# A change to a kernel

A Trainium2 kernel in raw Bass. Each change is traced through the code before it is run; then its result is given, and at the end why.

## The inputs

From the reference program:

~~~python
kernel_name = 'mk_seq_preln_d4_jaxref_r8_3aa8cc'
~~~

The reference program's inputs, by name, type and shape:

~~~text
L0_attn_x: float32 [2, 1024, 128]
L0_attn_gamma_in: float32 [128]
L0_attn_Wq: float32 [128, 1024]
L0_attn_Wk: float32 [128, 1024]
L0_attn_Wv: float32 [128, 1024]
L0_attn_gnn_w: float32 [2, 64, 64]
L0_attn_gnn_b: float32 [2, 64]
L0_attn_lin_w: float32 [64, 64]
L0_attn_lin_b: float32 [64]
L0_attn_Wo: float32 [1024, 128]
L0_attn_gamma_out: float32 [128]
L0_ffn_W1: float32 [128, 512]
L0_ffn_b1: float32 [512]
L0_ffn_quantum_phases: float32 [512]
L0_ffn_quantum_weights_real: float32 [512]
L0_ffn_quantum_weights_imag: float32 [512]
L0_ffn_W2: float32 [512, 128]
L0_ffn_b2: float32 [128]
L1_attn_w_qkv: float32 [192, 128]
L1_attn_w_out: float32 [128, 64]
L1_attn_b_out: float32 [128]
L1_ffn_Wg: float32 [128, 8]
L1_ffn_bg: float32 [8]
L1_ffn_W1: float32 [8, 128, 128]
L1_ffn_b1: float32 [8, 128]
L1_ffn_W2: float32 [8, 128, 128]
L1_ffn_b2: float32 [8, 128]
L2_attn_wg_w: float32 [128, 128]
L2_attn_wg_b: float32 [128]
L2_attn_wq_w: float32 [128, 128]
L2_attn_wq_b: float32 [128]
L2_attn_wk_w: float32 [128, 128]
L2_attn_wk_b: float32 [128]
L2_attn_wv_w: float32 [128, 128]
L2_attn_wv_b: float32 [128]
L2_attn_out_w: float32 [128, 128]
L2_attn_out_b: float32 [128]
L2_ffn_router_w: float32 [8, 128]
L2_ffn_wg: float32 [8, 128, 512]
L2_ffn_wu: float32 [8, 128, 512]
L2_ffn_wd: float32 [8, 512, 128]
L3_attn_W_in: float32 [128, 512]
L3_attn_conv_w: float32 [256, 4]
L3_attn_conv_b: float32 [256]
L3_attn_W_x: float32 [256, 40]
L3_attn_W_dt: float32 [8, 256]
L3_attn_b_dt: float32 [256]
L3_attn_A_log: float32 [256, 16]
L3_attn_D: float32 [256]
L3_attn_W_out: float32 [256, 128]
L3_ffn_gate_w: float32 [8, 128]
L3_ffn_gate_b: float32 [8]
L3_ffn_expert_bias: float32 [8]
L3_ffn_w1: float32 [8, 128, 512]
L3_ffn_b1: float32 [8, 512]
L3_ffn_w2: float32 [8, 512, 128]
L3_ffn_b2: float32 [8, 128]
~~~

## The kernel

This version passes the check below. Parts that the changes do not touch are left out, as marked.

~~~python
from contextlib import ExitStack
import concourse.bass as bass
from concourse import mybir
ALU = mybir.AluOpType
ACT = mybir.ActivationFunctionType
F32 = mybir.dt.float32
F32R = mybir.dt.float32r
BF16 = mybir.dt.bfloat16
I32 = mybir.dt.int32
AX_X = mybir.AxisListType.X
P = 128
NB = 2
SEQ = 1024
TOK = NB * SEQ
TT = TOK // P
ST = SEQ // P
EPS = 1e-5
class Count:
    def __init__(self, sem, start=0):
        self.sem = sem
        self.n = start
    def mark(self, ins, by=1):
        ins.then_inc(self.sem, by)
        self.n = self.n + by
    def then_wait(self, eng, ins):
        self.mark(ins)
        eng.wait_ge(self.sem, self.n)
# ... lines 28 to 32 left out
def ln_stats(dve, step, work, src, tiles, waits=None):
# ... lines 34 to 56 left out
def scope(nc, ctx, name):
    used = []
    def clear():
        nc.clear_and_free_semaphores(used)
        nc.all_engine_barrier()
    ctx.callback(clear)
    def sb(n, shape, dt=F32):
        return ctx.enter_context(nc.sbuf_tensor(f"{name}_{n}", shape, dt))
    def pb(n, shape, dt=F32):
        return ctx.enter_context(nc.psum_tensor(f"{name}_{n}", shape, dt))
    def sem(n):
        used.append(nc.alloc_semaphore(f"{name}_{n}"))
        return used[-1]
    return sb, pb, sem
def prenorm(nc, name, x, xnT, ident, rounds=1, gamma=None, xn_keep=None):
    with ExitStack() as ctx:
        sb, pb, sem = scope(nc, ctx, name)
        xn = xn_keep if xn_keep is not None else sb("xn", [P, TT, P])
        work = ln_work(sb, name, TT)
        bank = [pb(f"turned{n}", [P, 4, P]) for n in range(4)]
        step_done, ve_ready, root_ready = sem("step"), sem("ve_ready"), sem("root_ready")
        xn_ready, turned_ready, kept = sem("xn_ready"), sem("turned_ready"), sem("kept")
        block = ctx.enter_context(nc.Block(no_gpsimd_drain=True))
# ... lines 80 to 97 left out
        def _(act):
            for r in range(rounds):
                act.wait_ge(ve_ready, r + 1)
                act.activation(work["sd"][:, :], work["ve"][:, :], ACT.Sqrt).then_inc(root_ready, 1)
            for g in range(4):
                act.wait_ge(turned_ready, g + 1)
                act.activation(xnT[:, g * 512:(g + 1) * 512], bank[g][:, :, :].rearrange("p a b -> p (a b)"),
                               ACT.Copy, scale=1.0 if gamma is None else gamma).then_inc(kept, 1)
        @block.tensor
        def _(pe):
            for g in range(4):
                for j in range(4):
                    pe.wait_ge(xn_ready, 4 * g + j + 1)
                    mm = pe.transpose(bank[g][:, j, :], xn[:, 4 * g + j, :], ident[:, :])
                mm.then_inc(turned_ready, 1)
HEADS, DH = 16, 64
PAIRS = HEADS // 2
SCALE0 = DH ** -0.5
def l0_attention(nc, d, x, xnT, ident, const):
    with ExitStack() as ctx:
        sb, pb, sem = scope(nc, ctx, "l0a")
# ... lines 119 to 133 left out
        E = sb("E", [P, 2, 36 * P])
# ... lines 135 to 146 left out
        OT = sb("OT", [P, PAIRS, SEQ])
# ... lines 148 to 153 left out
        Y = sb("Y", [P, ST, P])
# ... lines 155 to 160 left out
        const_in, w_in, pool_step = sem("const_in"), sem("w_in"), sem("pool_step")
# ... lines 162 to 176 left out
        dve_step, dve_out, y_ready, y_kept = sem("dve_step"), sem("dve_out"), sem("y_ready"), sem("y_kept")
# ... lines 178 to 190 left out
        block = ctx.enter_context(nc.Block(no_gpsimd_drain=True))
# ... lines 192 to 664 left out
            def keep_out(n, pair, c):
                dve.wait_ge(ot_ready, n * 2 - (1 - c))
                flat = OT[:, :, :].rearrange("p a b -> p (a b)")
                if isinstance(pair, int):
                    dst = OT[:, pair - 1, c * 512:(c + 1) * 512]
                else:
                    dst = flat[:, bass.ds(pair * SEQ + (c * 512 - SEQ), 512)]
                dve.tensor_scalar(dst, prod[:, :], linb[:, :], None, ALU.add).then_inc(ot_kept, 1)
# ... lines 673 to 728 left out
def l0_ffn(nc, d, x, xnT):
    F = d["f0_w1"].shape[1]
    FC = F // P
    with ExitStack() as ctx:
        sb, pb, sem = scope(nc, ctx, "l0f")
        w1, w2 = sb("w1", [P, F]), sb("w2", [P, FC, P])
        vec = sb("vec", [P, 4, FC])
        b2 = sb("b2", [P, P])
# ... lines 737 to 739 left out
        hid = [pb(f"hid{n}", [P, 512]) for n in range(2)]
        outp = [pb(f"outp{n}", [P, 4, P]) for n in range(2)]
        w_in, bias_added = sem("w_in"), sem("bias_added")
        hid_ready, hid_kept, y_ready, sine_done = sem("hid_ready"), sem("hid_kept"), sem("y_ready"), sem("sine_done")
        q_ready, act_ready, out_ready, out_kept = sem("q_ready"), sem("act_ready"), sem("out_ready"), sem("out_kept")
        dve_step, angle_ready, trig_ready = sem("dve_step"), sem("angle_ready"), sem("trig_ready")
        items = [(g, c) for g in range(4) for c in range(FC)]
        block = ctx.enter_context(nc.Block(no_gpsimd_drain=True))
        @block.sync
        def _(sp):
            for dst, src in ((w1, d["f0_w1"]), (vec, d["f0_vec"]), (w2, d["f0_w2"]), (b2, d["f0_b2"].partition_broadcast(P))):
                sp.dma_start(dst[:], src).then_inc(w_in, 16)
        @block.gpsimd
        def _(pool):
            pool.wait_ge(w_in, 64)
            pool.tensor_tensor(x[:, :, :], x[:, :, :], b2[:, :].unsqueeze(1).broadcast_to([P, TT, P]),
                               ALU.add).then_inc(bias_added, 1)
# ... lines 757 to 824 left out
            def down(g):
                if g >= 2:
                    pe.wait_ge(out_kept, g - 1)
                for c in range(FC):
                    pe.wait_ge(act_ready, FC * g + c + 1)
                    for t in range(4):
                        mm = pe.matmul(outp[g % 2][:, t, :], a[:, g % 2, c, t * P:(t + 1) * P], w2[:, c, :],
                                       start=(c == 0 and t == 0), stop=(c == FC - 1), skip_group_check=True)
                mm.then_inc(out_ready, 1)
# ... lines 834 to 841 left out
def l1_attention(nc, d, x, xnT, ident):
    DI = d["a1_out"].shape[0]
    scale = DI ** -0.5
    with ExitStack() as ctx:
        sb, pb, sem = scope(nc, ctx, "l1a")
# ... lines 847 to 850 left out
        E = sb("E", [P, 2, 36 * P])
# ... lines 852 to 857 left out
        w_in, pool_step, dve_step, bf_ready = sem("w_in"), sem("pool_step"), sem("dve_step"), sem("bf_ready")
# ... lines 859 to 869 left out
        block = ctx.enter_context(nc.Block(no_gpsimd_drain=True))
        @block.sync
        def _(sp):
            for dst, src in ((wqkv[:, :], d["a1_qkv"]), (maskf[:, :], d["cmask"]), (wout[0:DI, :], d["a1_out"]),
                             (wout[DI:2 * DI, :], d["a1_out"]), (bout[:, :], d["a1_bout"].partition_broadcast(P))):
                sp.dma_start(dst, src).then_inc(w_in, 16)
        @block.gpsimd
        def _(pool):
            pool.memset(V1[:, :, :, DI:DI + 1], 1.0).then_inc(pool_step, 1)
            pool.wait_ge(pool_step, 1)
            pool.memset(ka[DI:DI + 1, :, :], 1.0).then_inc(pool_step, 1)
            pool.wait_ge(pool_step, 2)
            pool.wait_ge(w_in, 80)
            pool.tensor_tensor(x[:, :, :], x[:, :, :], bout[:, :].unsqueeze(1).broadcast_to([P, TT, P]),
                               ALU.add).then_inc(pool_step, 1)
            for b in range(2):
                for jt in range(ST):
                    pool.wait_ge(exp_done, ST * b + jt + 1)
                    tile = e_tile(b, jt, jt)
                    pool.affine_select(out=tile, in_=tile, compare_op=ALU.is_ge, fill=0.0, base=0,
                                       pattern=[[1, P]], channel_multiplier=-1).then_inc(masked, 1)
# ... lines 891 to 1026 left out
NE = 8
def first_best(dve, step, pick, score, best, rank, prio, shape):
    step.then_wait(dve, dve.tensor_reduce(best, score, AX_X, ALU.max))
    step.then_wait(dve, dve.tensor_tensor(rank, score, spread(best, shape), ALU.is_ge))
    step.then_wait(dve, dve.tensor_tensor(rank, rank, prio, ALU.mult))
    step.then_wait(dve, dve.tensor_reduce(best, rank, AX_X, ALU.max))
    step.then_wait(dve, dve.tensor_tensor(pick, rank, spread(best, shape), ALU.is_equal))
# ... lines 1034 to 1036 left out
        sb, pb, sem = scope(nc, ctx, name)
        wg, b2 = sb("wg", [P, NE]), sb("b2", [NE, P])
        bias = [sb(f"bias{n}", [P, NE]) for n in range(len(bkeys))]
        prio = sb("prio", [P, NE])
        score, rank, best = sb("score", [P, TT, NE]), sb("rank", [P, TT, NE]), sb("best", [P, TT])
        pickT = sb("pickT", [NE, TT, P])
        lg = pb("lg", [P, TT, NE])
        pt = [pb(f"pt{n}", [NE, 4, P]) for n in range(2)]
        bb = [pb(f"bb{n}", [P, 4, P]) for n in range(2)]
        w_in, lg_ready, dve_step, pick_ready = sem("w_in"), sem("lg_ready"), sem("dve_step"), sem("pick_ready")
        pt_ready, pt_kept, bb_ready, bb_added = sem("pt_ready"), sem("pt_kept"), sem("bb_ready"), sem("bb_added")
        block = ctx.enter_context(nc.Block(no_gpsimd_drain=True))
        NW = 16 * (3 + len(bkeys))
        @block.sync
        def _(sp):
            sp.dma_start(wg[:, :], d[wkey]).then_inc(w_in, 16)
            sp.dma_start(b2[:, :], d[b2key]).then_inc(w_in, 16)
            sp.dma_start(prio[:, :], d["prio"].partition_broadcast(P)).then_inc(w_in, 16)
            for t, k in zip(bias, bkeys):
                sp.dma_start(t[:, :], d[k].partition_broadcast(P)).then_inc(w_in, 16)
# ... lines 1057 to 1076 left out
        def _(act):
            for g in range(4):
                act.wait_ge(pt_ready, g + 1)
                act.activation(pickT[:, 4 * g:4 * g + 4, :], pt[g % 2][:, :, :], ACT.Copy).then_inc(pt_kept, 1)
# ... lines 1081 to 1097 left out
def experts_dense(nc, name, kind, d, keys, x, xnT, cw):
    upkeys, b1key, downkey = keys
    NU = len(upkeys)
    F = d[upkeys[0]].shape[1]
    FC = F // P
    with ExitStack() as ctx:
        sb, pb, sem = scope(nc, ctx, name)
        up = [[sb(f"up{j}_{u}", [P, F]) for u in range(NU)] for j in range(2)]
        down = [sb(f"down{j}", [P, FC, P]) for j in range(2)]
        b1 = [sb(f"b1_{j}", [P, FC]) for j in range(2)]
        a = sb("a", [P, 2, FC, 512])
        gate = sb("gate", [P, 2, 512])
        hid = [pb(f"hid{n}", [P, 512]) for n in range(2 * NU)]
        outp = [pb(f"outp{n}", [P, 4, P]) for n in range(2)]
        w_in = [sem("w_in0"), sem("w_in1")]
        hid_ready, gate_done, act_ready = sem("hid_ready"), sem("gate_done"), sem("act_ready")
        out_ready, out_added = sem("out_ready"), sem("out_added")
        per_w = 16 * (NU + 1 + (b1key is not None))
        func = {"gelu": ACT.Gelu, "relu": ACT.Relu, "silu": ACT.Silu}[kind]
        block = ctx.enter_context(nc.Block(no_gpsimd_drain=True))
        @block.sync
        def _(sp):
            def load(e, j):
                for u, k in enumerate(upkeys):
                    sp.dma_start(up[j][u][:, :], d[k][bass.ds(e * P, P), :]).then_inc(w_in[j], 16)
                sp.dma_start(down[j][:, :, :].rearrange("p a b -> p (a b)"), d[downkey][bass.ds(e * P, P), :]).then_inc(w_in[j], 16)
                if b1key is not None:
                    sp.dma_start(b1[j][:, :], d[b1key][bass.ds(e * P, P), :]).then_inc(w_in[j], 16)
            load(0, 0)
            load(1, 1)
            with sp.Fori(0, NE // 2 - 1) as i:
                for j in range(2):
                    sp.wait_ge(out_ready, i * 8 + 4 * (j + 1))
                    load(i * 2 + 2 + j, j)
# ... lines 1132 to 1206 left out
def l2_attention(nc, d, x, xnT, ident):
    NH = 16
    W = 3 * P + 1
    with ExitStack() as ctx:
        sb, pb, sem = scope(nc, ctx, "l2a")
# ... lines 1212 to 1219 left out
        O, OT = sb("O", [P, TT, P]), sb("OT", [P, TT, P])
# ... lines 1221 to 1223 left out
        outp = [pb(f"outp{n}", [P, 4, P]) for n in range(2)]
# ... lines 1225 to 1229 left out
        ot_ready, ot_kept, out_ready, out_added = sem("ot_ready"), sem("ot_kept"), sem("out_ready"), sem("out_added")
        dve_step = sem("dve_step")
        block = ctx.enter_context(nc.Block(no_gpsimd_drain=True))
        @block.sync
        def _(sp):
            for dst, src in ((wkgv, d["a2_wkgv"]), (bkgv, d["a2_bkgv"].partition_broadcast(P)), (wq, d["a2_wq"]),
                             (bq, d["a2_bq"]), (heads, d["heads"]), (wo, d["a2_wo"]), (bo, d["a2_bo"].partition_broadcast(P))):
                sp.dma_start(dst[:], src).then_inc(w_in, 16)
        @block.gpsimd
        def _(pool):
            pool.memset(KGV[:, :, 3 * P:W], 1.0).then_inc(one_set, 1)
            pool.wait_ge(w_in, 7 * 16)
            pool.tensor_tensor(x[:, :, :], x[:, :, :], bo[:, :].unsqueeze(1).broadcast_to([P, TT, P]),
                               ALU.add).then_inc(bo_added, 1)
# ... lines 1244 to 1362 left out
SLOTS = NE * CAP
SJ = SLOTS // P
ROW = P + 2
YROWS = 2 * TOK + SLOTS
def l2_moe(nc, d, x, xnT, ident, norm):
    with ExitStack() as ctx:
        sb, pb, sem = scope(nc, ctx, "moe")
        XR = [sb(f"XR{k}", [P, TT, ROW]) for k in range(2)]
        XS = sb("XS", [P, SJ, ROW])
        idx = sb("idx", [P, 2, TT], I32)
        W = {n: sb("W" + n, [P, NE, 512]) for n in ("g", "u", "d")}
        slots = nc.dram_tensor("moe_slots", (SLOTS + 2 * TOK, ROW), F32, kind="Internal").ap()
        Y = nc.dram_tensor("moe_Y", (YROWS, P), F32, kind="Internal").ap()
        w_in, slots_set, y_set = sem("w_in"), sem("slots_set"), sem("y_set")
# ... lines 1377 to 1379 left out
def route_slots(nc, d, xnT, ident, XR, XS, idx, W, slots, Y, w_in, slots_set, y_set):
    R = P // NE
    DIGITS = 8
    with ExitStack() as ctx:
        sb, pb, sem = scope(nc, ctx, "rt")
        wr, prio = sb("wr", [P, NE]), sb("prio", [P, NE])
# ... lines 1386 to 1388 left out
        prob, rank = sb("prob", [P, TT, NE]), sb("rank", [P, TT, NE])
        picks = sb("picks", [P, 2, TT, NE])
        chosen = sb("chosen", [P, TT, NE])
        best, tot = sb("best", [P, TT]), sb("tot", [P, TT])
        wide = sb("wide", [P, TT, P])
        WR, keep, eq, cum = (sb(n, [P, TOK]) for n in ("WR", "keep", "eq", "cum"))
# ... lines 1395 to 1397 left out
        tokid, dump, base = sb("tokid", [P, TT]), sb("dump", [P, 2, TT]), sb("base", [P, NE])
        kept2, prod2 = sb("kept2", [P, 2, TT, NE]), sb("prod2", [P, 2, TT, NE])
        place, slotf, live = sb("place", [P, 2, TT]), sb("slotf", [P, 2, TT]), sb("live", [P, 2, TT])
        posc = sb("posc", [P, TT, NE])
        lg = pb("lg", [P, TT, NE])
# ... lines 1403 to 1405 left out
        c_in, lg_ready, exp_in, exp_done, wide_ready = (sem(n) for n in ("c_in", "lg_ready", "exp_in", "exp_done", "wide_ready"))
        wt_ready, wr_kept, flag_ready, votes_ready = sem("wt_ready"), sem("wr_kept"), sem("flag_ready"), sem("votes_ready")
        wk_ready, wp_ready, pk_ready, pp_ready = sem("wk_ready"), sem("wp_ready"), sem("pk_ready"), sem("pp_ready")
        dve_step, pool_step = sem("dve_step"), sem("pool_step")
        blank_ready, ids_made = sem("blank_ready"), sem("ids_made")
        block = ctx.enter_context(nc.Block(no_gpsimd_drain=True))
        @block.sync
        def _(sp):
# ... lines 1414 to 1424 left out
            rows = slots[0:SLOTS, :].rearrange("(j p) w -> p j w", p=P)
# ... lines 1426 to 1429 left out
        def _(pool):
# ... lines 1431 to 1434 left out
            step.mark(pool.iota(tokid[:, :], pattern=[[P, TT]], base=0, channel_multiplier=1,
                                allow_small_or_imprecise_dtypes=True))
            step.mark(pool.iota(dump[:, :], pattern=[[P, 2 * TT]], base=SLOTS + 1, channel_multiplier=1,
                                allow_small_or_imprecise_dtypes=True))
            step.mark(pool.iota(base[:, :], pattern=[[CAP, NE]], base=0, channel_multiplier=0,
                                allow_small_or_imprecise_dtypes=True))
# ... lines 1441 to 1443 left out
            pool.iota(XS[:, :, P + 1], pattern=[[P, SJ]], base=2 * TOK, channel_multiplier=1,
                      allow_small_or_imprecise_dtypes=True).then_inc(blank_ready, 1)
# ... lines 1446 to 1470 left out
        def _(act):
            act.wait_ge(exp_in, 1)
            act.activation(prob[:, :, :], prob[:, :, :], ACT.Exp).then_inc(exp_done, 1)
            for g in range(4):
                act.wait_ge(wt_ready, g + 1)
                act.activation(WR[:, g * 512:(g + 1) * 512], wt[g][:, :], ACT.Copy).then_inc(wr_kept, 1)
        @block.vector
        def _(dve):
            step = Count(dve_step)
            shape = [P, TT, NE]
# ... lines 1481 to 1522 left out
            both = [P, 2, TT, NE]
# ... lines 1524 to 1542 left out
def expert_slots(nc, x, ident, XR, XS, idx, W, slots, Y, w_in, slots_set, y_set):
    FC = 4
    with ExitStack() as ctx:
        sb, pb, sem = scope(nc, ctx, "e2")
        XT = sb("XT", [P, SLOTS])
        a = sb("a", [P, 2, FC, CAP])
        gate = sb("gate", [P, 2, CAP])
        eo = sb("eo", [P, SJ, P])
        home = sb("home", [P, SJ], I32)
        back = sb("back", [P, 2, TT, P])
        hid = [pb(f"hid{n}", [P, 512]) for n in range(4)]
        outp = [pb(f"outp{n}", [P, 4, P]) for n in range(4)]
        put, turned, turn_kept, home_set = sem("put"), sem("turned"), sem("turn_kept"), sem("home_set")
        hid_ready, gate_done, act_ready = sem("hid_ready"), sem("gate_done"), sem("act_ready")
        out_ready, down_done, out_kept, sent, added = sem("out_ready"), sem("down_done"), sem("out_kept"), sem("sent"), sem("added")
        rows_in = [sem(f"rows_in{g}") for g in range(SJ // 4)]
        back_in = [sem(f"back_in{g}") for g in range(4)]
        block = ctx.enter_context(nc.Block(no_gpsimd_drain=True))
# ... lines 1561 to 1565 left out
        def _(pool):
            for t in range(TT):
                for k in range(2):
                    pool.indirect_dma_start(slots, bass.IndirectOffsetOnAxis(ap=idx[:, k, t:t + 1], axis=0),
                                            XR[k][:, t, :], None).then_inc(put, 16)
            for j in range(SJ):
                if j == 0:
                    pool.wait_ge(home_set, 1)
                pool.wait_ge(out_kept, j + 1)
                pool.indirect_dma_start(Y, bass.IndirectOffsetOnAxis(ap=home[:, j:j + 1], axis=0),
                                        eo[:, j, :], None).then_inc(sent, 16)
        @block.sync
        def _(sp):
            sp.wait_ge(put, 16 * 2 * TT)
            for g in range(SJ // 4):
                rows = slots[g * 512:(g + 1) * 512, :].rearrange("(j p) w -> p j w", p=P)
                sp.dma_start(XS[:, 4 * g:4 * g + 4, :], rows).then_inc(rows_in[g], 16)
            sp.wait_ge(sent, 16 * SJ)
            for g in range(4):
                for k in range(2):
                    y = Y[k * TOK + g * 512:k * TOK + (g + 1) * 512, :].rearrange("(t p) w -> p t w", p=P)
                    sp.dma_start(back[:, k, 4 * g:4 * g + 4, :], y).then_inc(back_in[g], 16)
        @block.tensor
        def _(pe):
            for g in range(SJ // 4):
                pe.wait_ge(rows_in[g], 16)
                if g >= 4:
                    pe.wait_ge(turn_kept, g - 3)
                for t in range(4):
                    mm = pe.transpose(outp[g % 4][:, t, :], XS[:, 4 * g + t, 0:P], ident[:, :])
                mm.then_inc(turned, 1)
            pe.wait_ge(w_in, 16 * 3 * NE)
            pe.wait_ge(turn_kept, SJ // 4)
            def up(e):
                for c in range(FC):
                    n = e * FC + c
                    wait(pe, act_ready, n - 1)
                    cols = slice(e * CAP, (e + 1) * CAP)
                    pe.matmul(hid[n % 2 * 2][:, 0:CAP], W["g"][:, e, c * P:(c + 1) * P], XT[:, cols], start=True, stop=True)
                    pe.matmul(hid[n % 2 * 2 + 1][:, 0:CAP], W["u"][:, e, c * P:(c + 1) * P], XT[:, cols],
                              start=True, stop=True).then_inc(hid_ready, 1)
            def down(e):
                pe.wait_ge(act_ready, (e + 1) * FC)
                for j, s0, s1 in tiles_of(e):
                    if s0 == j * P and j >= 4:
                        pe.wait_ge(out_kept, j - 3)
                    r = slice(s0 - j * P, s1 - j * P)
                    for c in range(FC):
                        mm = pe.matmul(outp[j % 4][r, 0, :], a[:, e % 2, c, s0 - e * CAP:s1 - e * CAP],
                                       W["d"][:, e, c * P:(c + 1) * P], start=(c == 0), stop=(c == FC - 1),
                                       skip_group_check=True)
                    if s1 == (j + 1) * P:
                        mm.then_inc(out_ready, 1)
                if s1 < (j + 1) * P:
                    mm.then_inc(down_done, 1)
            for e in range(NE):
                up(e)
                if e:
                    down(e - 1)
            down(NE - 1)
        @block.scalar
        def _(act):
            for g in range(SJ // 4):
                act.wait_ge(turned, g + 1)
                act.activation(XT[:, g * 512:(g + 1) * 512], outp[g % 4][:, :, :].rearrange("p a b -> p (a b)"),
                               ACT.Copy).then_inc(turn_kept, 1)
            for n in range(NE * FC):
                act.wait_ge(hid_ready, n + 1)
                wait(act, act_ready, n - 1)
                act.activation(gate[:, n % 2, :], hid[n % 2 * 2][:, 0:CAP], ACT.Silu).then_inc(gate_done, 1)
        @block.vector
        def _(dve):
            for g in range(SJ // 4):
                dve.wait_ge(rows_in[g], 16)
            dve.tensor_copy(home[:, :], XS[:, :, P + 1]).then_inc(home_set, 1)
            def mult(e):
                for c in range(FC):
                    n = e * FC + c
                    dve.wait_ge(gate_done, n + 1)
                    if e >= 2 and c == 0:
                        if e % 2:
                            dve.wait_ge(out_ready, (e - 1) * CAP // P)
                        else:
                            dve.wait_ge(down_done, e // 2)
                    dve.tensor_tensor(a[:, e % 2, c, :], gate[:, n % 2, :], hid[n % 2 * 2 + 1][:, 0:CAP],
                                      ALU.mult).then_inc(act_ready, 1)
            def weigh(e):
                for j in range(SJ):
                    if done_by[j] == e:
                        dve.wait_ge(out_ready, j + 1)
                        dve.tensor_scalar(eo[:, j, :], outp[j % 4][:, 0, :], XS[:, j, P:P + 1], None, ALU.mult).then_inc(out_kept, 1)
            for e in range(NE):
                mult(e)
                if e:
                    weigh(e - 1)
            weigh(NE - 1)
            for g in range(4):
                s = x[:, 4 * g:4 * g + 4, :]
                dve.wait_ge(back_in[g], 32)
                for k in range(2):
# ... lines 1666 to 1671 stand in the diff
    NS = d["m_alog"].shape[1]
    RK = d["m_wdt"].shape[0]
    KC = d["m_conv"].shape[1]
    PAD = KC - 1
    with ExitStack() as ctx:
        sb, pb, sem = scope(nc, ctx, "mx")
        win = sb("win", [P, 2 * DI])
        conv, convb = sb("conv", [P, HALF, KC]), sb("convb", [P, HALF])
        wdt8, wbc = sb("wdt8", [P, HALF, RK]), sb("wbc", [P, HALF, 2 * NS])
# ... lines 1681 to 1685 left out
        XI = sb("XI", [P, HALF, NB, PAD + SEQ])
        XC, SZ, DT = (sb(n, [P, HALF, TOK]) for n in ("XC", "SZ", "DT"))
        V, Ex = sb("V", [P, TOK]), sb("Ex", [P, TOK])
        dt8 = sb("dt8", [RK, TOK])
        bc, rest = sb("bc", [96, TOK], BF16), sb("rest", [32, TOK])
        dBu, hst = sb("dBu", [P, 3, SEQ]), sb("hst", [P, 3, SEQ])
        BB, CC = sb("BB", [P, 3, SEQ]), sb("CC", [P, 2, SEQ])
        Bp, Cp = pb("Bp", [P, SEQ]), pb("Cp", [P, SEQ])
        dA, ysum = pb("dA", [P, SEQ]), pb("ysum", [P, SEQ])
        work = [Bp, Cp, ysum, dA]
        outp = [Bp, Cp]
# ... lines 1697 to 1704 left out
        a_exp, a_ready, du_ready, dve_step = sem("a_exp"), sem("a_ready"), sem("du_ready"), sem("dve_step")
# ... lines 1706 to 1709 left out
        out_ready, out_added, bc_ready, ysum_ready = sem("out_ready"), sem("out_added"), sem("bc_ready"), sem("ysum_ready")
        block = ctx.enter_context(nc.Block(no_gpsimd_drain=True))
# ... lines 1712 to 1718 left out
        def _(sp):
            for dst, k in loads:
                sp.dma_start(dst[:], d[k]).then_inc(w_in, 16)
        @block.tensor
        def _(pe):
            pe.wait_ge(w_in, NW)
            items = [(p, h, b) for p in range(2) for h in range(HALF) for b in range(NB)]
            for n, (p, h, b) in enumerate(items):
                if n >= 4:
                    pe.wait_ge(proj_kept, n - 3)
                for c in range(2):
                    mm = pe.matmul(work[n % 4][:, c * 512:(c + 1) * 512], win[:, p * DI + h * P:p * DI + (h + 1) * P],
                                   xnT[:, b * SEQ + c * 512:b * SEQ + (c + 1) * 512], start=True, stop=True)
# ... lines 1732 to 1751 left out
            def rows(out, r, b, ready):
# ... lines 1753 to 1799 left out
        def _(act):
# ... lines 1801 to 1817 left out
            for h in range(HALF):
                if h:
                    act.wait_ge(dt_ready, h)
                for b in range(NB):
                    act.wait_ge(step_ready, NB * h + b + 1)
                    act.activation(Ex[:, b * SEQ:(b + 1) * SEQ], work[NB * h + b][:, :], ACT.Abs,
                                   bias=bdt[:, h:h + 1]).then_inc(abs_ready, 1)
                    act.activation(V[:, b * SEQ:(b + 1) * SEQ], work[NB * h + b][:, :], ACT.Identity,
                                   bias=bdt[:, h:h + 1]).then_inc(v_kept, 1)
# ... lines 1827 to 1878 left out
        def _(dve):
# ... lines 1880 to 1883 left out
            for n, (h, b) in enumerate((h, b) for h in range(HALF) for b in range(NB)):
# ... lines 1885 to 1887 left out
                for k in range(1, KC):
                    ins = dve.scalar_tensor_tensor(s, XI[:, h, b, k:k + SEQ], conv[:, h, k:k + 1], s, ALU.mult, ALU.add)
# ... lines 1890 to 1897 left out
            for b in range(NB):
                c = slice(b * SEQ, (b + 1) * SEQ)
                step.then_wait(dve, dve.tensor_copy(bc[0:32, c], rest[:, c]))
                step.then_wait(dve, dve.tensor_tensor(rest[:, c], rest[:, c], bc[0:32, c], ALU.subtract))
                step.then_wait(dve, dve.tensor_copy(bc[32:64, c], rest[:, c]))
                step.then_wait(dve, dve.tensor_copy(bc[64:96, c], bc[32:64, c]))
                step.then_wait(dve, dve.tensor_tensor(rest[:, c], rest[:, c], bc[32:64, c], ALU.subtract))
                ins = dve.tensor_copy(bc[64:96, c], rest[:, c])
                if b == NB - 1:
                    ins.then_inc(bc_ready, 1)
                else:
                    step.then_wait(dve, ins)
            dve.wait_ge(a_exp, 1)
            dve.tensor_scalar(A[:, :, :], A[:, :, :], -1.0, None, ALU.mult).then_inc(a_ready, 1)
            for h in range(HALF):
# ... lines 1913 to 1916 left out
                step.then_wait(dve, dve.tensor_scalar(hst[:, 0:2, :].rearrange("p a b -> p (a b)"), Ex[:, :], 1.0, 1.0, ALU.add, ALU.subtract))
                step.then_wait(dve, dve.tensor_tensor(Ex[:, :], Ex[:, :], hst[:, 0:2, :].rearrange("p a b -> p (a b)"), ALU.subtract))
# ... lines 1919 to 1951 left out
            for b in range(NB):
                for g in range(2):
                    dve.wait_ge(out_ready, NB * b + g + 1)
                    s = x[:, b * ST + 4 * g:b * ST + 4 * g + 4, :]
                    dve.tensor_tensor(s, outp[b][:, g * 512:(g + 1) * 512].rearrange("p (t w) -> p t w", t=4), s,
                                      ALU.add).then_inc(y_ready, 1)
def more_layouts(a, out):
    import numpy as np
    def chunks(w):
        return w.reshape(-1, P, w.shape[-1]).transpose(1, 0, 2)
    def experts(w):
        e, r, c = w.shape
# ... lines 1964 to 1976 left out
    kgv = ("wk", "wg", "wv")
# ... lines 1978 to 1982 left out
    for n in ("wg", "wu", "wd"):
        out["f2_" + n] = experts(a["L2_ffn_" + n])
    out["m_win"], out["m_conv"], out["m_wdt"] = a["L3_attn_W_in"], a["L3_attn_conv_w"], a["L3_attn_W_dt"]
    out["m_conv3"] = chunks(a["L3_attn_conv_w"])
    for n, k in (("convb", "conv_b"), ("bdt", "b_dt"), ("D", "D")):
        out["m_" + n] = a["L3_attn_" + k].reshape(-1, P).T
    rk = a["L3_attn_W_dt"].shape[0]
    out["m_wx_dt"], out["m_wx_bc"] = chunks(a["L3_attn_W_x"][:, :rk]), chunks(a["L3_attn_W_x"][:, rk:])
    out["m_alog"], out["m_alog3"] = a["L3_attn_A_log"], chunks(a["L3_attn_A_log"])
    out["m_wout"] = chunks(a["L3_attn_W_out"])
    out["f3_wg"] = a["L3_ffn_gate_w"].T
# ... lines 1994 to 2001 stand in the diff
    out["pickrow"] = (i[:, None] == 16 * np.arange(NE)[None]).astype(f)
    dig = (i[:, None] % 16) << (28 - 4 * np.arange(8))[None]
    dig[:, 0] = np.minimum(i % 16, 7) << 28
    out["digits"] = dig.astype(np.int32)
    out["sel32"] = (np.arange(96)[:, None] % 32 == np.arange(32)[None]).astype(f)
def program(nc, d, out, upto=99, start=0):
    with ExitStack() as ctx:
        sb, pb, sem = scope(nc, ctx, "main")
        x = sb("x", [P, TT, P])
        xnT = sb("xnT", [P, TOK])
# ... lines 2012 to 2018 stand in the diff
                sp.dma_start(ident[:, :], d["eye"]).then_inc(first_in, 16)
                sp.dma_start(gin[:, :], d["gin"]).then_inc(first_in, 16)
                for t in range(4):
                    sp.dma_start(x[:, 4 * t:4 * t + 4, :], d["x"][:, 4 * t:4 * t + 4, :]).then_inc(first_in, 16)
                sp.wait_ge(first_in, 6 * 16)
        def layer(n, name, f, **k):
            if start <= n < upto:
                prenorm(nc, "n" + name, x, xnT, ident, **k)
                f()
        layer(0, "0", lambda: l0_attention(nc, d, x, xnT, ident, None), rounds=2, gamma=gin[:, :])
        layer(1, "1", lambda: l0_ffn(nc, d, x, xnT))
        layer(2, "2", lambda: l1_attention(nc, d, x, xnT, ident))
        def l1_ffn():
            gate_top1(nc, "g1", d, ("f1_wg", ("f1_bg",), "f1_b2"), x, xnT, ident, pick)
# ... lines 2033 to 2052 stand in the diff
    out = {}
    out["x"] = a["L0_attn_x"].reshape(TT, P, P).transpose(1, 0, 2)
    wq, wk, wv = (a["L0_attn_" + n].reshape(P, PAIRS, P) for n in ("Wq", "Wk", "Wv"))
    out["wqkv"] = np.stack([wq, wk, wv], 2).transpose(1, 0, 2, 3).reshape(PAIRS * P, 3 * P)
    out["wo"] = a["L0_attn_Wo"].reshape(PAIRS, P, P).transpose(1, 0, 2)
    out["gnn_w"], out["gnn_bc"] = a["L0_attn_gnn_w"], a["L0_attn_gnn_b"].reshape(-1, DH, 1)
    out["lin_w"], out["lin_b"] = a["L0_attn_lin_w"], a["L0_attn_lin_b"].reshape(DH, 1)
    out["gin"], out["gout"] = a["L0_attn_gamma_in"].reshape(P, 1), a["L0_attn_gamma_out"].reshape(1, P)
    more_layouts(a, out)
# ... lines 2062 to 2064 left out
def kernel(**inputs):
# ... lines 2066 to 2070 left out
    d = {n: nc.dram_tensor(f"in_{n}", v.shape, mybir.dt.from_np(v.dtype), kind="ExternalInput").ap()
         for n, v in arrays.items()}
    out = nc.dram_tensor("out_x", (P, TT, P), F32, kind="ExternalOutput").ap()
# ... lines 2074 to 2077 left out
~~~

## The check

Each version is built for the chip and then run in the instruction-level simulator with its race detector on. The run must end, and the outputs must be finite and agree with the reference within bounds. A version can fail by a data race, a semaphore race, a deadlock, NaN or inf, wrong values, a read of memory that it has not written, or a refusal by the build. The simulator fills memory that was never written with NaN and refuses most reads of bytes that still belong to an earlier tile. The race detector takes semaphore waits and drains, with what follows from them, as order. Queue order serves between TensorE's matmuls and transposes, except in the row-tile case below; on another engine it does not order a compute instruction's write after an earlier compute instruction's read, whatever the distance. It also counts as data races, when nothing orders them, two engines on one PSUM bank and 32-partition quadrant, reads included; two matmuls from different row tiles of one tiling mode into one bank and quadrant; and two Pool instructions in which different Q7 cores both read or both write the same 16 partitions, the cores being counted from each operand's start partition. A wait on an engine's compute instruction covers its earlier compute instructions. Most reads of SBUF or PSUM bytes last written under another tensor's name are refused, padding included.

## Change 1, to the kernel above

~~~diff
--- before.py
+++ after.py
@@ -1666,6 +1666,284 @@
                     if k:
                         dve.wait_ge(added, 2 * g + 1)
                     dve.tensor_tensor(s, s, back[:, k, 4 * g:4 * g + 4, :], ALU.add).then_inc(added, 1)
+TJ = (TOK + NE * (P - 1)) // P
+F3 = 4
+def l3_moe(nc, d, x, xnT, ident, out, norm):
+    with ExitStack() as ctx:
+        sb, pb, sem = scope(nc, ctx, "me3")
+        XR = sb("XR", [P, TT, ROW])
+        XS = sb("XS", [P, TJ, ROW])
+        idx = sb("idx", [P, TT], I32)
+        eid = sb("eid", [P, TJ], I32)
+        pick = sb("pick", [P, TT, NE])
+        b1t = sb("b1t", [P, F3, TJ])
+        W1, W2 = sb("W1", [P, NE * 512]), sb("W2", [P, NE * 512])
+        b2 = sb("b2", [NE, P])
+        slots = nc.dram_tensor("me3_slots", (TJ * P, ROW), F32, kind="Internal").ap()
+        Y = nc.dram_tensor("me3_Y", (TOK + TJ * P, P), F32, kind="Internal").ap()
+        w1_in, w2_in, slots_set = sem("w1_in"), sem("w2_in"), sem("slots_set")
+        norm(XR[:, :, 0:P])
+        gate_slots(nc, d, xnT, ident, XR, XS, idx, eid, pick, b1t, W1, W2, b2, slots, w1_in, w2_in, slots_set)
+        expert_tiles(nc, x, ident, XR, XS, idx, eid, pick, b1t, W1, W2, b2, slots, Y, w1_in, w2_in, out)
+def gate_slots(nc, d, xnT, ident, XR, XS, idx, eid, pick, b1t, W1, W2, b2, slots, w1_in, w2_in, slots_set):
+    with ExitStack() as ctx:
+        sb, pb, sem = scope(nc, ctx, "g3")
+        wg, prio, before = sb("wg", [P, NE]), sb("prio", [P, NE]), sb("before", [P, P])
+        bias = [sb(f"bias{n}", [P, NE]) for n in range(2)]
+        b1 = sb("b1", [NE, F3 * P])
+        ones = sb("ones", [P, P])
+        score, rank, best = sb("score", [P, TT, NE]), sb("rank", [P, TT, NE]), sb("best", [P, TT])
+        tot, cum, keepon = sb("tot", [P, NE, TT]), sb("cum", [P, NE, TT]), sb("keepon", [P, NE, TT])
+        counti, tilesf, tcum, base = sb("counti", [P, NE], I32), sb("tilesf", [P, NE]), sb("tcum", [P, NE]), sb("base", [P, NE])
+        place, slotf = sb("place", [P, TT, NE]), sb("slotf", [P, TT])
+        tileno, after, eidf = sb("tileno", [P, TJ]), sb("after", [P, TJ, NE]), sb("eidf", [P, TJ])
+        own, hot = sb("own", [NE, 1]), sb("hot", [NE, TJ])
+        lg, pre, all_ = pb("lg", [P, TT, NE]), pb("pre", [P, TT * NE]), pb("all", [P, TT, NE])
+        bt = pb("bt", [P, F3, TJ])
+        c_in, lg_ready, pick_ready, pre_ready, all_ready = sem("c_in"), sem("lg_ready"), sem("pick_ready"), sem("pre_ready"), sem("all_ready")
+        hot_ready, bt_ready, bt_kept = sem("hot_ready"), sem("bt_ready"), sem("bt_kept")
+        dve_step, pool_step, ids_made, blank_ready = sem("dve_step"), sem("pool_step"), sem("ids_made"), sem("blank_ready")
+        block = ctx.enter_context(nc.Block(no_gpsimd_drain=True))
+        @block.sync
+        def _(sp):
+            for dst, src in ((wg, d["f3_wg"]), (prio, d["prio"].partition_broadcast(P)), (before, d["before"]),
+                             (bias[0], d["f3_bg"].partition_broadcast(P)), (bias[1], d["f3_be"].partition_broadcast(P)),
+                             (b1, d["f3_b1row"]), (b2, d["f3_b2"])):
+                sp.dma_start(dst[:], src).then_inc(c_in, 16)
+            for e in range(NE):
+                sp.dma_start(W1[:, e * 512:(e + 1) * 512], d["f3_w1"][e * P:(e + 1) * P, :]).then_inc(w1_in, 16)
+            for e in range(NE):
+                sp.dma_start(W2[:, e * 512:(e + 1) * 512], d["f3_w2"][e * P:(e + 1) * P, :]).then_inc(w2_in, 16)
+            sp.wait_ge(blank_ready, 1)
+            sp.dma_start(slots.rearrange("(j p) w -> p j w", p=P), XS[:, :, :]).then_inc(slots_set, 16)
+            sp.wait_ge(slots_set, 16)
+        @block.gpsimd
+        def _(pool):
+            step = Count(pool_step)
+            step.mark(pool.memset(ones[:, :], 1.0))
+            step.mark(pool.memset(keepon[:, :, :], 1.0))
+            step.mark(pool.iota(tileno[:, :], pattern=[[1, TJ]], base=0, channel_multiplier=0,
+                                allow_small_or_imprecise_dtypes=True))
+            step.mark(pool.iota(own[:, :], pattern=[[0, 1]], base=0, channel_multiplier=1,
+                                allow_small_or_imprecise_dtypes=True))
+            pool.wait_ge(pool_step, step.n)
+            step.mark(pool.memset(keepon[:, :, 0:1], 0.0))
+            step.mark(pool.memset(XS[:, :, :], 0.0))
+            step.mark(pool.memset(XR[:, :, P:P + 1], 0.0))
+            pool.iota(XR[:, :, P + 1], pattern=[[P, TT]], base=0, channel_multiplier=1,
+                      allow_small_or_imprecise_dtypes=True).then_inc(ids_made, 1)
+            pool.wait_ge(pool_step, step.n)
+            pool.iota(XS[:, :, P + 1], pattern=[[P, TJ]], base=TOK, channel_multiplier=1,
+                      allow_small_or_imprecise_dtypes=True).then_inc(blank_ready, 1)
+            pool.wait_ge(ids_made, 1)
+        @block.tensor
+        def _(pe):
+            pe.wait_ge(c_in, 7 * 16)
+            for t in range(TT):
+                mm = pe.matmul(lg[:, t, :], xnT[:, t * P:(t + 1) * P], wg[:, :], start=True, stop=True)
+            mm.then_inc(lg_ready, 1)
+            pe.wait_ge(pool_step, 7)
+            pe.wait_ge(pick_ready, 1)
+            flat = pick[:, :, :].rearrange("p t e -> p (t e)")
+            pe.matmul(all_[:, :, :].rearrange("p t e -> p (t e)"), ones[:, :], flat, start=True, stop=True).then_inc(all_ready, 1)
+            pe.matmul(pre[:, :], before[:, :], flat, start=True, stop=True).then_inc(pre_ready, 1)
+            pe.wait_ge(hot_ready, 1)
+            for c in range(F3):
+                mm = pe.matmul(bt[:, c, :], b1[:, c * P:(c + 1) * P], hot[:, :], start=True, stop=True)
+            mm.then_inc(bt_ready, 1)
+        @block.scalar
+        def _(act):
+            act.wait_ge(bt_ready, 1)
+            act.activation(b1t[:, :, :], bt[:, :, :], ACT.Copy).then_inc(bt_kept, 1)
+            act.wait_ge(bt_kept, 1)
+        @block.vector
+        def _(dve):
+            step = Count(dve_step)
+            shape = [P, TT, NE]
+            dve.wait_ge(c_in, 7 * 16)
+            dve.wait_ge(lg_ready, 1)
+            src = lg
+            for t in bias:
+                step.then_wait(dve, dve.tensor_tensor(score[:, :, :], src[:, :, :],
+                                                      t[:, :].unsqueeze(1).broadcast_to(shape), ALU.add))
+                src = score
+            first_best(dve, step, pick[:, :, :], score[:, :, :], best[:, :], rank[:, :, :],
+                       prio[:, :].unsqueeze(1).broadcast_to(shape), shape)
+            dve.engine_nop().then_inc(pick_ready, 1)
+            dve.wait_ge(pool_step, 7)
+            dve.wait_ge(all_ready, 1)
+            step.then_wait(dve, dve.tensor_copy(tot[:, :, :], all_[:, :, :].rearrange("p t e -> p e t")))
+            step.then_wait(dve, dve.tensor_tensor_scan(cum[:, :, :].rearrange("p e t -> p (e t)"),
+                                                       keepon[:, :, :].rearrange("p e t -> p (e t)"),
+                                                       tot[:, :, :].rearrange("p e t -> p (e t)"), 0.0, ALU.mult, ALU.add))
+            step.then_wait(dve, dve.tensor_scalar(counti[:, :], cum[:, :, TT - 1], float(P - 1), None, ALU.add))
+            step.then_wait(dve, dve.tensor_scalar(counti[:, :], counti[:, :], 7, None, ALU.arith_shift_right))
+            step.then_wait(dve, dve.tensor_copy(tilesf[:, :], counti[:, :]))
+            step.then_wait(dve, dve.tensor_tensor_scan(tcum[:, :], ones[:, 0:NE], tilesf[:, :], 0.0, ALU.mult, ALU.add))
+            step.mark(dve.tensor_tensor(base[:, :], tcum[:, :], tilesf[:, :], ALU.subtract))
+            both = [P, TJ, NE]
+            step.mark(dve.tensor_tensor(after[:, :, :], tileno[:, :].unsqueeze(2).broadcast_to(both),
+                                        tcum[:, :].unsqueeze(1).broadcast_to(both), ALU.is_ge))
+            step.mark(dve.tensor_tensor(cum[:, :, :], cum[:, :, :], tot[:, :, :], ALU.subtract))
+            dve.wait_ge(step.sem, step.n)
+            step.mark(dve.tensor_reduce(eidf[:, :], after[:, :, :], AX_X, ALU.add))
+            dve.wait_ge(pre_ready, 1)
+            step.then_wait(dve, dve.tensor_tensor(place[:, :, :], pre[:, :].rearrange("p (t e) -> p t e", e=NE),
+                                                  cum[:, :, :].rearrange("p e t -> p t e"), ALU.add))
+            step.mark(dve.scalar_tensor_tensor(place[:, :, :], base[:, :].unsqueeze(1).broadcast_to(shape), float(P),
+                                               place[:, :, :], ALU.mult, ALU.add))
+            step.mark(dve.tensor_scalar(eidf[:, :], eidf[:, :], float(NE - 1), None, ALU.min))
+            dve.wait_ge(step.sem, step.n)
+            step.mark(dve.tensor_tensor(place[:, :, :], place[:, :, :], pick[:, :, :], ALU.mult))
+            dve.tensor_scalar(hot[:, :], eidf[0:NE, :], own[:, :], None, ALU.is_equal).then_inc(hot_ready, 1)
+            step.mark(dve.tensor_copy(eid[:, :], eidf[:, :]))
+            dve.wait_ge(step.sem, step.n)
+            step.then_wait(dve, dve.tensor_reduce(slotf[:, :], place[:, :, :], AX_X, ALU.add))
+            step.then_wait(dve, dve.tensor_copy(idx[:, :], slotf[:, :]))
+def expert_tiles(nc, x, ident, XR, XS, idx, eid, pick, b1t, W1, W2, b2, slots, Y, w1_in, w2_in, out):
+    GROUPS = [(j, min(j + 4, TJ)) for j in range(0, TJ, 4)]
+    NG = len(GROUPS)
+    with ExitStack() as ctx:
+        sb, pb, sem = scope(nc, ctx, "e3")
+        XT = sb("XT", [P, TJ * P])
+        w1s = sb("w1s", [P, 2, 512])
+        a = sb("a", [P, 2, F3, P])
+        eo = sb("eo", [P, TJ, P])
+        home = sb("home", [P, TJ], I32)
+        back = sb("back", [P, TT, P])
+        pickT = sb("pickT", [NE, TT, P])
+        bank = [pb(f"bank{n}", [P, 4, P]) for n in range(4)]
+        hid = [pb(f"hid{n}", [P, F3, P]) for n in range(2)]
+        outp = [pb(f"outp{n}", [P, P]) for n in range(2)]
+        put, turned, turn_kept, home_set = sem("put"), sem("turned"), sem("turn_kept"), sem("home_set")
+        pt_ready, pt_kept, bb_ready, bb_added = sem("pt_ready"), sem("pt_kept"), sem("bb_ready"), sem("bb_added")
+        w1_set, hid_ready, low_done, high_done = sem("w1_set"), sem("hid_ready"), sem("low_done"), sem("high_done")
+        out_ready, out_kept, sent, added, stored = sem("out_ready"), sem("out_kept"), sem("sent"), sem("added"), sem("stored")
+        rows_in = [sem(f"rows_in{g}") for g in range(NG)]
+        back_in = [sem(f"back_in{g}") for g in range(4)]
+        block = ctx.enter_context(nc.Block(no_gpsimd_drain=True))
+        @block.gpsimd
+        def _(pool):
+            for t in range(TT):
+                pool.indirect_dma_start(slots, bass.IndirectOffsetOnAxis(ap=idx[:, t:t + 1], axis=0),
+                                        XR[:, t, :], None).then_inc(put, 16)
+            pool.wait_ge(home_set, 1)
+            for j in range(TJ):
+                pool.wait_ge(out_kept, j + 1)
+                pool.indirect_dma_start(Y, bass.IndirectOffsetOnAxis(ap=home[:, j:j + 1], axis=0),
+                                        eo[:, j, :], None).then_inc(sent, 16)
+        @block.sync
+        def _(sp):
+            sp.wait_ge(put, 16 * TT)
+            for g, (j0, j1) in enumerate(GROUPS):
+                rows = slots[j0 * P:j1 * P, :].rearrange("(j p) w -> p j w", p=P)
+                sp.dma_start(XS[:, j0:j1, :], rows).then_inc(rows_in[g], 16)
+            sp.wait_ge(sent, 16 * TJ)
+            for g in range(4):
+                y = Y[g * 512:(g + 1) * 512, :].rearrange("(t p) w -> p t w", p=P)
+                sp.dma_start(back[:, 4 * g:4 * g + 4, :], y).then_inc(back_in[g], 16)
+            for g in range(4):
+                sp.wait_ge(added, g + 1)
+                sp.dma_start(out[:, 4 * g:4 * g + 4, :], x[:, 4 * g:4 * g + 4, :]).then_inc(stored, 16)
+            sp.wait_ge(stored, 4 * 16)
+        @block.tensor
+        def _(pe):
+            for g in range(4):
+                for t in range(4):
+                    mm = pe.transpose(bank[g % 2][0:NE, t, :], pick[:, 4 * g + t, :], ident[:, :])
+                mm.then_inc(pt_ready, 1)
+                pe.wait_ge(pt_kept, g + 1)
+                if g >= 2:
+                    pe.wait_ge(bb_added, g - 1)
+                for t in range(4):
+                    mm = pe.matmul(bank[2 + g % 2][:, t, :], pickT[:, 4 * g + t, :], b2[:, :], start=True, stop=True)
+                mm.then_inc(bb_ready, 1)
+            pe.wait_ge(bb_added, 4)
+            which = [pe.value_load(eid[0:1, j:j + 1], min_val=0, max_val=NE - 1) for j in range(TJ)]
+            for g, (j0, j1) in enumerate(GROUPS):
+                pe.wait_ge(rows_in[g], 16)
+                if g >= 4:
+                    pe.wait_ge(turn_kept, g - 3)
+                for j in range(j0, j1):
+                    mm = pe.transpose(bank[g % 4][:, j - j0, :], XS[:, j, 0:P], ident[:, :])
+                mm.then_inc(turned, 1)
+            pe.wait_ge(w2_in, 16 * NE)
+            pe.wait_ge(turn_kept, NG)
+            def up(j):
+                if j >= 2:
+                    pe.wait_ge(low_done, j - 1)
+                    pe.wait_ge(high_done, j - 1)
+                pe.wait_ge(w1_set, j + 1)
+                for c in range(F3):
+                    mm = pe.matmul(hid[j % 2][:, c, :], w1s[:, j % 2, c * P:(c + 1) * P],
+                                   XT[:, j * P:(j + 1) * P], start=True, stop=True)
+                mm.then_inc(hid_ready, 1)
+            def down(j):
+                if j >= 2:
+                    pe.wait_ge(out_kept, j - 1)
+                pe.wait_ge(low_done, j + 1)
+                pe.wait_ge(high_done, j + 1)
+                for c in range(F3):
+                    mm = pe.matmul(outp[j % 2][:, :], a[:, j % 2, c, :], W2[:, bass.ds(which[j] * 512 + c * P, P)],
+                                   start=(c == 0), stop=(c == F3 - 1))
+                mm.then_inc(out_ready, 1)
+            for j in range(TJ):
+                up(j)
+                if j:
+                    down(j - 1)
+            down(TJ - 1)
+        @block.scalar
+        def _(act):
+            for g in range(4):
+                act.wait_ge(pt_ready, g + 1)
+                act.activation(pickT[:, 4 * g:4 * g + 4, :], bank[g % 2][0:NE, :, :], ACT.Copy).then_inc(pt_kept, 1)
+            for g, (j0, j1) in enumerate(GROUPS):
+                act.wait_ge(turned, g + 1)
+                act.activation(XT[:, j0 * P:j1 * P], bank[g % 4][:, 0:j1 - j0, :].rearrange("p a b -> p (a b)"),
+                               ACT.Copy).then_inc(turn_kept, 1)
+            for j in range(TJ):
+                act.wait_ge(hid_ready, j + 1)
+                if j >= 2:
+                    act.wait_ge(out_ready, j - 1)
+                for c in range(2):
+                    ins = act.activation(a[:, j % 2, c, :], hid[j % 2][:, c, :], ACT.Relu, bias=b1t[:, c, j:j + 1])
+                ins.then_inc(low_done, 1)
+        @block.vector
+        def _(dve):
+            for g in range(4):
+                dve.wait_ge(bb_ready, g + 1)
+                s = x[:, 4 * g:4 * g + 4, :]
+                dve.tensor_tensor(s, bank[2 + g % 2][:, :, :], s, ALU.add).then_inc(bb_added, 1)
+            which = [dve.value_load(eid[0:1, j:j + 1], min_val=0, max_val=NE - 1) for j in range(TJ)]
+            dve.wait_ge(w1_in, 16 * NE)
+            def fetch(j):
+                if j >= 2:
+                    dve.wait_ge(hid_ready, j - 1)
+                dve.tensor_copy(w1s[:, j % 2, :], W1[:, bass.ds(which[j] * 512, 512)]).then_inc(w1_set, 1)
+            fetch(0)
+            fetch(1)
+            for g in range(NG):
+                dve.wait_ge(rows_in[g], 16)
+            dve.tensor_copy(home[:, :], XS[:, :, P + 1]).then_inc(home_set, 1)
+            def keep_out(j):
+                dve.wait_ge(out_ready, j + 1)
+                dve.tensor_copy(eo[:, j, :], outp[j % 2][:, :]).then_inc(out_kept, 1)
+            for j in range(TJ):
+                dve.wait_ge(low_done, j + 1)
+                if j >= 2:
+                    dve.wait_ge(out_ready, j - 1)
+                for c in range(2, F3):
+                    ins = dve.tensor_scalar(a[:, j % 2, c, :], hid[j % 2][:, c, :], b1t[:, c, j:j + 1], 0.0, ALU.add, ALU.max)
+                ins.then_inc(high_done, 1)
+                if j + 2 < TJ:
+                    fetch(j + 2)
+                if j:
+                    keep_out(j - 1)
+            keep_out(TJ - 1)
+            for g in range(4):
+                dve.wait_ge(back_in[g], 16)
+                s = x[:, 4 * g:4 * g + 4, :]
+                dve.tensor_tensor(s, s, back[:, 4 * g:4 * g + 4, :], ALU.add).then_inc(added, 1)
 def l3_mixer(nc, d, x, xnT, ident):
     DI = d["m_conv"].shape[0]
     HALF = DI // P
@@ -1994,8 +2272,10 @@
     out["f3_bg"], out["f3_be"] = a["L3_ffn_gate_b"].reshape(1, NE), a["L3_ffn_expert_bias"].reshape(1, NE)
     out["f3_w1"], out["f3_w2"], out["f3_b2"] = experts(a["L3_ffn_w1"]), experts(a["L3_ffn_w2"]), a["L3_ffn_b2"]
     out["f3_b1"] = experts(a["L3_ffn_b1"][:, :, None])
+    out["f3_b1row"] = a["L3_ffn_b1"]
     i = np.arange(P)
     f = np.float32
+    out["before"] = (i[:, None] < i[None]).astype(f)
     out["heads"] = np.concatenate([i[:, None] // 8 == i[None] // 8, i[:, None] // 8 == np.arange(16)[None]], 1).astype(f)
     out["prio"] = np.arange(NE, 0, -1).reshape(1, NE).astype(f)
     out["same16"] = (i[:, None] // 16 == i[None] // 16).astype(f)
@@ -2012,7 +2292,7 @@
         ident = sb("ident", [P, P])
         gin = sb("gin", [P, 1])
         pick = sb("pick", [P, TT, NE])
-        first_in, out_done = sem("first_in"), sem("out_done")
+        first_in = sem("first_in")
         with nc.Block(no_gpsimd_drain=True) as block:
             @block.sync
             def _(sp):
@@ -2033,20 +2313,11 @@
             experts_dense(nc, "e1", "gelu", d, (("f1_w1",), "f1_b1", "f1_w2"), x, xnT, pick)
         def l2_ffn():
             l2_moe(nc, d, x, xnT, ident, lambda keep: prenorm(nc, "n5", x, xnT, ident, xn_keep=keep))
-        def l3_ffn():
-            gate_top1(nc, "g3", d, ("f3_wg", ("f3_bg", "f3_be"), "f3_b2"), x, xnT, ident, pick)
-            experts_dense(nc, "e3", "relu", d, (("f3_w1",), "f3_b1", "f3_w2"), x, xnT, pick)
         layer(3, "3", l1_ffn)
         layer(4, "4", lambda: l2_attention(nc, d, x, xnT, ident))
         l2_ffn()
         layer(6, "6", lambda: l3_mixer(nc, d, x, xnT, ident))
-        layer(7, "7", l3_ffn)
-        with nc.Block(no_gpsimd_drain=True) as block:
-            @block.sync
-            def _(sp):
-                for t in range(4):
-                    sp.dma_start(out[:, 4 * t:4 * t + 4, :], x[:, 4 * t:4 * t + 4, :]).then_inc(out_done, 16)
-                sp.wait_ge(out_done, 4 * 16)
+        l3_moe(nc, d, x, xnT, ident, out, lambda keep: prenorm(nc, "n7", x, xnT, ident, xn_keep=keep))
 def layouts(inputs):
     import numpy as np
     a = {k: np.ascontiguousarray(np.asarray(v)) for k, v in inputs.items()}
~~~

### Trace

1. The hunks.
- Hunk 1 adds `TJ = (2048 + 8*127)//128 = 23`, `F3 = 4` and three functions. `l3_moe` adds XR, XS, idx, eid, pick, b1t, W1, W2, b2 and the DRAM tensors slots and Y. `gate_slots` adds PSUM lg, pre, all, bt and the semaphores c_in, pool_step, dve_step, pick_ready and others. `expert_tiles` adds bank0-3, hid0-1, outp0-1.
- Hunk 2 adds the host arrays `f3_b1row` and `before`.
- Hunk 3 drops the semaphore `out_done`.
- Hunk 4 removes `l3_ffn` and the final store block with its `out_done` wait, and calls `l3_moe`, which stores `out` and waits `stored` 64.

2. Space. PSUM: gate_slots uses 4 tensors, expert_tiles 4+2+2 = 8 banks at most. SBUF per partition in expert_tiles: XR 8320, XS 11960, W1+W2 32768, XT 11776, eo 11776, back 8192, pickT 8192, w1s and a 4096 each, x+xnT 16384. That is about 120 KiB and fits.

3. gate_slots, Pool. `pool_step` marks 1-4 are ones, keepon, tileno, own. The wait at 4 orders `memset(keepon[:, :, 0:1])` after the full memset. Marks 5-7 are keepon column 0, XS and XR column P. The iota into XR column P+1 touches bytes disjoint from column P. The XS iota follows the wait at 7. PE and DVE wait for 7, the final count. `own` sits on 8 partitions written by one core, and tileno before it is another tensor. SP waits `blank_ready` before reading XS. XR[:, :, 0:P] is written by `norm` through `xn_keep`, in lines left out.

4. gate_slots, PE. `c_in` has seven DMAs, and the wait is 112, the full count. `lg` takes 16 single matmuls into one bank, which clears bits but keeps data. `all_` and `pre` follow `pick_ready`. DVE reads `all_` after `all_ready` while PE may write `pre`, so the two must lie in different banks. Each is 512 bytes, and the allocator's placement is not printed. `pick_ready` rides on `dve.engine_nop()`, which follows the `then_wait` on the `pick` write in `first_best`, so the write is complete before the increment.

5. gate_slots, DVE, instruction by instruction. Name the instructions:
- C1 `tensor_scalar(counti, cum[:, :, TT - 1], ...)`, then a wait. This read of cum completes before A3 overwrites it.
- Shift, copy to tilesf, scan to tcum, each followed by a wait.
- A1 writes base, A2 writes after, A3 is `cum = cum - tot`, then `dve.wait_ge(step.sem, step.n)`. Their operands are disjoint apart from shared reads of tcum.
- B1 `step.mark(tensor_reduce(eidf, after))`, then B2 `then_wait(place = pre + cum)`. The wait on B2 covers B1.
- D1 updates place in place, D2 updates eidf in place, then a wait.
- E1 is place*pick, E2 writes hot from `eidf[0:NE]`, E3 copies eid, then a wait. slotf and idx follow with waits.

Is any write placed after an unordered read? No: eidf is not written after D2, and place is rewritten only after waits. `dve_step` has one incrementing engine.

6. Values. counti = count+127 is an exact integer, and the shift by 7 gives ceil(count/128). The sum of tiles is at most (2048+1016)/128 = 23.9, so 23 = TJ. The scan with keepon 0 at t=0 restarts per expert, and cum-tot is the exclusive prefix over tiles. `before[k,m] = k<m` as the stationary operand gives the count of earlier partitions. Slot = 128*base + prefix, below 2944. eid[j] counts experts with tcum ≤ j. With tiles 3,0,2, tcum is 3,3,5: j=0..2 gives 0 and j=3 gives 2, skipping the empty expert. `min(NE-1)` caps the unused tiles. `bt[:, c, j] = b1[eid[j], c*128+m]`, assuming F = 512, as W1's 512 columns also require. The shift uses an int immediate on int32 in and out. The Trainium skill's page "DVE: scalar operands, raw-bit mode, write accounting and state across instructions" lists arithmetic shift right among the ALU operations. Whether the builder accepts this form is not printed.

7. expert_tiles, first phase. bank[g%2] is rewritten at g+2 after PE's wait `pt_kept ≥ g+1`, which covers ACT's read. bank[2+g%2] at g=2 waits `bb_added ≥ 1` and at g=3 waits for 2, the DVE reads of g=0 and g=1. `pe.wait_ge(bb_added, 4)` frees banks 2-3, and `pt_kept ≥ 4` frees banks 0-1 before the XS transposes. The groups are 6, the last being (20,23). Group 4 waits `turn_kept ≥ 1` and group 5 waits for 2. ACT's `bank[...][:, 0:3, :]` reads only written columns.

8. DRAM ordering. The blank fill of slots is awaited in the earlier block (`slots_set` 16). The scatter gives `put` 256, the full count, before the loads. XS is overwritten by loads after that barrier. Blank rows carry home = 2048 + slot, below 2048+2944 rows of Y, and are unique. Every token is scattered, so Y[0:2048] is fully written before `sent ≥ 368`. `w1_in` and `w2_in` belong to the outer scope and are awaited at 128 each. Those DMAs cross the block end, but only W1 and W2 are touched, and both stay allocated.

9. Main loop, hid[j%2]. ACT reads c=0,1 after `hid_ready ≥ j+1`. DVE reads c=2,3 of the same bank. Is that two engines on one bank? `dve.wait_ge(low_done, j + 1)` puts DVE after ACT's last read and, through it, after PE. up(j+2) waits low_done and high_done ≥ j+1.
- `a[:, j%2]`: both writers wait `out_ready ≥ j-1`, which is down(j-2).
- w1s: fetch(j) waits `hid_ready ≥ j-1`, which is up(j-2).
- outp: down(j) waits `out_kept ≥ j-1`.
- x: the final adds need order after the `bb_added` writes on DVE. The chain bb_added 4 → PE → out_ready → DVE's wait gives it.

10. Deadlock. PE order is up0, up1, down0, up2, down1 and so on. up2 needs w1_set 3, from fetch(2) in DVE trip 0, which needs hid_ready 1. down2 needs out_kept 1, from keep_out(0) in DVE trip 1, which needs low_done 2, from ACT after up1, and out_ready 1, from down0; up1 and down0 are both earlier on PE. ACT trip 2 needs out_ready 1, from down0. Last: down(22) needs out_kept 21, from trip 21. No cycle appears.

11. Registers. `which = [pe.value_load(...) for j in range(TJ)]` holds 23 values live at once on PE and 23 on DVE, plus the derived offsets `which[j]*512 + c*P`: 92 on PE and 23 on DVE. The Trainium skill does not say how many registers a sequencer has. The dynamic offset on PE is on the moving operand, W2, while the stationary w1s is staged by DVE at a fixed address. eid is written in the earlier block, behind `all_engine_barrier`, and lies in 0..7.

12. Weighing. No unordered access, miscounted wait, cycle or wrong index follows from the printed lines. The open risks are a build refusal over the registers of step 11 or the shift of step 6, and the unprinted PSUM placement of step 4. None can be shown from the code. The riskiest new access is the split read of `hid[j % 2]` by ACT and DVE, closed by `dve.wait_ge(low_done, j + 1)`. The forecast is a pass, with a build refusal the main alternative.

Verdict before the run: it passes the check (chance of passing: 50 in 100).

### Result

The version passed the check.

## Why change 1 passed

A near version read memory that it had not written, or went out of bounds:

~~~text
RuntimeError: Attempt to read data for sbuf tensor me3_XR (id: 234) accessed memory that's potentially conflicting with
  - mx_win (line 64, 
~~~

From that version to this one:

~~~diff
--- before.py
+++ after.py
@@ -1730,4 +1730,5 @@
             step.mark(pool.memset(keepon[:, :, 0:1], 0.0))
             step.mark(pool.memset(XS[:, :, :], 0.0))
+            step.mark(pool.memset(XR[:, :, P:P + 1], 0.0))
             pool.iota(XR[:, :, P + 1], pattern=[[P, TT]], base=0, channel_multiplier=1,
                       allow_small_or_imprecise_dtypes=True).then_inc(ids_made, 1)
@@ -1742,5 +1743,5 @@
                 mm = pe.matmul(lg[:, t, :], xnT[:, t * P:(t + 1) * P], wg[:, :], start=True, stop=True)
             mm.then_inc(lg_ready, 1)
-            pe.wait_ge(pool_step, 6)
+            pe.wait_ge(pool_step, 7)
             pe.wait_ge(pick_ready, 1)
             flat = pick[:, :, :].rearrange("p t e -> p (t e)")
@@ -1770,5 +1771,5 @@
                        prio[:, :].unsqueeze(1).broadcast_to(shape), shape)
             dve.engine_nop().then_inc(pick_ready, 1)
-            dve.wait_ge(pool_step, 6)
+            dve.wait_ge(pool_step, 7)
             dve.wait_ge(all_ready, 1)
             step.then_wait(dve, dve.tensor_copy(tot[:, :, :], all_[:, :, :].rearrange("p t e -> p e t")))
~~~

The easiest place to break was the full-width read of `XR` by the scatter in `expert_tiles`, which sends `XR[:, t, :]`, all ROW = 130 columns. `xn_keep` covers columns 0 to 127 and the iota writes column 129. No new instruction computes with column 128, but the DMA reads it. Its only writer is `step.mark(pool.memset(XR[:, :, P:P + 1], 0.0))`.

The deciding rule is the check's: most reads of SBUF or PSUM bytes last written under another tensor's name are refused. The near version lacked that memset, and its message names `me3_XR` against `mx_win`, the `sb("win", ...)` of `l3_mixer`, the layer just before. The printed message does not name the reader. It is likely the scatter, the only instruction in the new code that reads that column.

The memset is mark 7 of `pool_step`. The second `pool.wait_ge(pool_step, step.n)` waits for it, and the scope's `all_engine_barrier` follows before the scatter is issued.

On a chip (not run), the near version would likely only carry stale bytes into `slots` and `XS` column 128. After the loads into `XS`, `expert_tiles` reads just `XS[:, j, 0:P]` and `XS[:, :, P + 1]` of it. The simulator pass settles nothing about the chip.

The trace in hindsight. The forecast was right. Step 3 decided it by listing mark 7 as the write of XR column 128, but no step tied that write to the scatter's read of all 130 columns. Step 12 named the `hid` split, closed by `dve.wait_ge(low_done, j + 1)`, as riskiest. Step 3 rested on left-out lines for the `xn_keep` write, and step 6 assumed F = 512. The pass settles these for build and simulator, along with the open doubts: the placement of `all_` and `pre` (step 4), the int32 `arith_shift_right` (step 6) and the 23 `value_load` registers per engine (step 11).

To carry over. When a new SBUF tensor with extra columns, such as ROW = P + 2, is moved whole by a DMA, list a writer under that tensor's name for every column, including one that nothing computes with.
